# A change to a kernel

A Trainium2 kernel in raw Bass. Each change is traced through the code before it is run; then its result is given, and at the end why.

## The inputs

From the reference program:

~~~python
kernel_name = 'mk_xattn_ffn_d1_seqx_r8_6a6c9f'
~~~

The reference program's inputs, by name, type and shape:

~~~text
x: float32 [16, 256, 128]
ctx_1024: float32 [16, 1601, 128]
mask_BxS2_ik0: int32 [16, 1601]
L0_xattn_Wq: float32 [128, 128]
L0_xattn_bq: float32 [128]
L0_xattn_Wk: float32 [128, 128]
L0_xattn_bk: float32 [128]
L0_xattn_Wv: float32 [128, 128]
L0_xattn_bv: float32 [128]
L0_ffn_norm_scale: float32 [128]
L0_ffn_w_router: float32 [8, 128]
L0_ffn_w_up: float32 [8, 512, 128]
L0_ffn_w_down: float32 [8, 128, 256]
~~~

## The kernel

This version passes the check below. Parts that the changes do not touch are left out, as marked.

~~~python
from contextlib import ExitStack
import concourse.bass as bass
from concourse import mybir
F32 = mybir.dt.float32
I32 = mybir.dt.int32
# ... lines 6 to 11 stand in the diff
MASKED = -1e30
LOWEST = -3.4e38
BANK = 512
def wait(eng, sem, value):
    if not isinstance(value, int) or value > 0:
        eng.wait_ge(sem, value)
def xattn_moe(nc, x, ctx_rows, ctx_cols, mask, wq, wk_t, wv, bq, bk, bv, norm_scale, w_router_t,
              w_up_t, w_down_t, out):
    B, SQ, D = x.shape
    SK = ctx_rows.shape[1]
    E, _, H2 = w_up_t.shape
    H = H2 // 2
    QT = SQ // P
    UNITS = B * QT
    TOK = B * SQ
    KT = -(-SK // P)
    TAIL = SK - (KT - 1) * P
# ... lines 29 to 43 stand in the diff
        def sb(name, shape, dt=F32):
            return st.enter_context(nc.sbuf_tensor(name, shape, dt))
        def sem(name):
            return st.enter_context(nc.semaphore(name))
        wq_sb = sb("wq_sb", [P, D])
        wkt_sb = sb("wkt_sb", [P, D])
        wv_sb = sb("wv_sb", [P, D])
        wr_sb = sb("wr_sb", [P, E])
        wup_sb = sb("wup_sb", [P, E, H2])
        wdn_sb = sb("wdn_sb", [P, E, HC, D])
        bq_col = sb("bq_col", [P, 1])
        bk_col = sb("bk_col", [P, 1])
        bv_rows = sb("bv_rows", [P, D])
        norm_rows = sb("norm_rows", [P, D])
        ident = sb("ident", [P, P])
        spare = sb("spare", [P, 1])
        minus_half = sb("minus_half", [P, QT])
        iota_i = sb("iota_i", [P, E], I32)
        iota_f = sb("iota_f", [P, E])
        x_in = sb("x_in", [P, 2, QT, D])
        xn1 = sb("xn1", [P, 2, QT, D])
        ctx_sb = sb("ctx_sb", [P, 2, KT, D])
        ctxt_sb = sb("ctxt_sb", [P, 2, SK])
        mask_i = sb("mask_i", [B, SK], I32)
# ... lines 68 to 72 left out
        qbk = sb("qbk", [P, 2, QT])
        st1 = sb("st1", [P, QT, 6])
        mv1 = sb("mv1", [P, QT, 2])
        ve1 = sb("ve1", [P, QT])
        rstd1 = sb("rstd1", [P, QT])
# ... lines 78 to 86 left out
        x1 = sb("x1", [P, RING, D])
# ... lines 88 to 91 left out
        rstd2 = sb("rstd2", [P, 1])
        y = sb("y", [P, 2, D])
        ysq = sb("ysq", [P, D])
# ... lines 95 to 100 stand in the diff
        top_f = sb("top_f", [P, 2, 2])
# ... lines 102 to 118 stand in the diff
        ps_o = ps[:, 6, :]
        ps_misc = ps[:, 7, :]
        s_consts = sem("consts_loaded")
        s_experts = sem("experts_loaded")
        s_mbias = [sem(f"mbias_loaded{j}") for j in range(2)]
        s_x = [sem(f"x_loaded{j}") for j in range(2)]
        s_ctx = [sem(f"ctx_loaded{j}") for j in range(2)]
        s_ctxt = [sem(f"ctxt_loaded{j}") for j in range(2)]
# ... lines 127 to 138 stand in the diff
        s_attn = sem("attn_ready")
        s_xt = sem("xt_ready")
        s_qt = sem("qt_ready")
# ... lines 142 to 148 stand in the diff
        s_ot = sem("o_t_ready")
        s_xtc = sem("xt_copied")
# ... lines 151 to 156 stand in the diff
        s_max2 = sem("max2_done")
        s_ebias = sem("ebias_ready")
        s_gtc = sem("gt_copied")
# ... lines 160 to 162 left out
        s_x1 = sem("x1_ready")
# ... lines 164 to 176 left out
        s_xn2 = sem("xn2_ready")
        s_lg = sem("logits_copied")
# ... lines 179 to 181 left out
        s_topf = sem("top_f_ready")
        s_den = sem("den_ready")
        s_w1 = sem("gate1_ready")
        s_w2 = sem("gate2_ready")
        s_hot = sem("hot_ready")
# ... lines 187 to 206 stand in the diff
                b = 2 * i + j
                wait(sp, s_xn1, b - 1)
                wait(sp, s_xb, b - 1)
                sp.dma_start(x_in[:, j], x_tiles[b]).then_inc(s_x[j], 16)
                wait(sp, s_scores, QT * (b - 1))
                sp.dma_start(ctxt_sb[:, j], ctx_cols[b]).then_inc(s_ctxt[j], 16)
                if isinstance(i, int) and b == 0:
                    sp.wait_ge(s_mstore, 16)
                wait(sp, s_max, QT * (b - 1))
                sp.dma_start(mbias[:, j], mbias_dram[b].partition_broadcast(P)).then_inc(s_mbias[j], 16)
                wait(sp, s_pv, QT * (b - 1))
                sp.dma_start(ctx_sb[:, j, 0:KT - 1],
                             ctx_rows[b][0:(KT - 1) * P].rearrange("(t p) d -> p t d", p=P)).then_inc(s_ctx[j], 16)
                sp.dma_start(ctx_sb[0:TAIL, j, KT - 1], ctx_rows[b][(KT - 1) * P:SK]).then_inc(s_ctx[j], 16)
            sp.dma_start(mask_i[:], mask).then_inc(s_mask, 16)
            for dst, src in ((wq_sb[:], wq), (wkt_sb[:], wk_t), (bq_col[:], bq), (bk_col[:], bk)):
                sp.dma_start(dst, src).then_inc(s_consts, 16)
            load(0, 0)
            for dst, src in ((wv_sb[:], wv), (wr_sb[:], w_router_t), (bv_rows[:], bv.partition_broadcast(P)),
                             (norm_rows[:], norm_scale.partition_broadcast(P))):
                sp.dma_start(dst, src).then_inc(s_consts, 16)
# ... lines 228 to 246 stand in the diff
                wait(pool, s_base, QT * (b - 1))
                wait(pool, s_xn2, QT * (b - 1))
                for t in range(QT):
                    last = pool.tensor_tensor(x1[:, 2 * j + t], x_in[:, j, t], bv_rows[:], ALU.add)
                last.then_inc(s_xb, 1)
            def rstd_of_x(i, j):
                pool.wait_ge(s_ve1, 2 * i + j + 1)
                wait(pool, s_xn1, 2 * i + j)
                pool.tensor_tensor(rstd1[:], ve1[:], minus_half[:], ALU.pow).then_inc(s_rs1, 1)
            def slot(i, k):
                u = 4 * i + k
                if is_unit(u - 1):
                    pool.wait_ge(s_ve2, u)
                    wait(pool, s_y, u - 1)
                    pool.tensor_tensor(rstd2[:], ve2[:], minus_half[:, 0:1], ALU.pow).then_inc(s_rs2, 1)
                    pool.wait_ge(s_ms, u)
# ... lines 263 to 285 stand in the diff
            act.dma_start(mbias_dram, mbias_rows[:]).then_inc(s_mstore, 16)
            act.wait_ge(s_consts, N_CONSTS)
            def prep_xt(i, j):
                b = 2 * i + j
                act.wait_ge(s_xt, b + 1)
                wait(act, s_qt, b)
                act.activation(xt_sb[:], ps_misc[:, 0:SQ], ACT.Copy).then_inc(s_xtc, 1)
            def prep_qt(i, j):
                b = 2 * i + j
                act.wait_ge(s_qt, b + 1)
                wait(act, s_gt, b)
                act.activation(qt_sb[:], ps_misc[:, 0:SQ], ACT.Identity, bias=bq_col[:]).then_inc(s_qtc, 1)
            def exp_unit(i, k):
                u = 4 * i + k
                act.wait_ge(s_ebias, u + 1)
                wait(act, s_turned, GROUPS * (u - 1))
                wait(act, s_rsum, u - 3)
                act.activation(probs[:, k % 2], scores[:, k % 2], ACT.Exp, bias=ebias[:, k:k + 1], scale=SCALE,
                               accum_out=esum[:, k:k + 1]).then_inc(s_exp, 1)
            def slot(i, k):
                u = 4 * i + k
                nxt = (i, k // 2 + 1) if k < 2 else (i + 1, 0)
                prep = k % 2 == 0 and is_unit(u + 2)
                if prep:
                    prep_xt(*nxt)
                if is_unit(u):
                    wait(act, s_pv, u - 1)
                    for g in range(GROUPS - 1):
                        if g == 2 and prep:
                            prep_qt(*nxt)
                        act.wait_ge(s_turned, GROUPS * u + g + 1)
                        act.activation(probs_t[:, k % 2, g * BANK:(g + 1) * BANK], ps_turn[:, g % 2],
                                       ACT.Copy).then_inc(s_pt_act, 1)
                if is_unit(u + 1):
                    exp_unit(*((i, k + 1) if k < 3 else (i + 1, 0)))
                if is_unit(u):
                    act.wait_ge(s_pv, u + 1)
                    wait(act, s_attn, u - 1)
                    act.activation(o_t[:, k % 2], ps_o[:, 0:P], ACT.Copy).then_inc(s_ot, 1)
                if is_unit(u - 3):
                    act.wait_ge(s_sd, u - 2)
                    wait(act, s_gates, u - 4)
# ... lines 328 to 352 stand in the diff
                dve.memset(spare[:, 0:1], 0.0)
            def ln1(i, j):
                b = 2 * i + j
                dve.wait_ge(s_x[j], 16 * (i + 1))
                for t in range(QT):
                    last = dve.bn_stats(st1[:, t], x_in[:, j, t])
                last.then_inc(s_st1, 1)
                dve.wait_ge(s_st1, b + 1)
                take_waits()
                for t in range(QT):
                    last = dve.bn_aggr(mv1[:, t], st1[:, t])
                last.then_inc(s_mv1, 1)
                dve.wait_ge(s_mv1, b + 1)
                dve.tensor_scalar(ve1[:], mv1[:, :, 1], LN_EPS, None, ALU.add).then_inc(s_ve1, 1)
                dve.wait_ge(s_rs1, b + 1)
                wait(dve, s_xt, b - 1)
                for t in range(QT):
                    last = dve.tensor_scalar(xn1[:, j, t], x_in[:, j, t], mv1[:, t, 0:1], rstd1[:, t:t + 1],
                                             ALU.subtract, ALU.mult)
                last.then_inc(s_xn1, 1)
            def prep_gt(i, j):
                b = 2 * i + j
                dve.wait_ge(s_gt, b + 1)
                wait(dve, s_scores, QT * (b - 1))
                dve.tensor_copy(gt_sb[:, j], ps_misc[:, 0:SQ]).then_inc(s_gtc, 1)
                wait(dve, s_ebias, QT * (b - 1))
                dve.tensor_copy(qbk[:, j], ps_misc[:, SQ:SQ + QT]).then_inc(s_qbk, 1)
            def maximum(i, k):
# ... lines 381 to 385 left out
                wait(dve, s_exp, u - 1)
                take_waits()
                dve.tensor_tensor_reduce(out=scores[:, k % 2], in0=ps_scores[:, 0:SK], in1=mbias[:, j], scale=1.0,
                                         scalar=LOWEST, op0=ALU.add, op1=ALU.max,
# ... lines 390 to 392 left out
                dve.tensor_scalar(smax2[:, k:k + 1], smax[:, k:k + 1], c, -SCALE, ALU.add, ALU.mult).then_inc(s_max2, 1)
                dve.wait_ge(s_max2, u + 1)
                dve.scalar_tensor_tensor(ebias[:, k:k + 1], c, SCALE, smax2[:, k:k + 1], ALU.mult,
                                         ALU.add).then_inc(s_ebias, 1)
            def post(i, k, kk):
# ... lines 398 to 400 left out
                dve.reciprocal(rsum[:, r:r + 1], esum[:, r:r + 1]).then_inc(s_rsum, 1)
# ... lines 402 to 404 left out
                dve.scalar_tensor_tensor(x1[:, r], ps_o[:, 0:D], rsum[:, r:r + 1], x1[:, r], ALU.mult,
                                         ALU.add).then_inc(s_x1, 1)
            def ln2(i, kk):
                u = 4 * i + kk
                r, q = kk % 4, kk % 2
                dve.wait_ge(s_x1, u + 1)
# ... lines 411 to 415 left out
                dve.tensor_scalar(ve2[:], mv2[:, 1:2], LN_EPS, None, ALU.add).then_inc(s_ve2, 1)
                dve.wait_ge(s_rs2, u + 1)
                wait(dve, s_base, u - 1)
                dve.tensor_scalar(y[:, q], x1[:, r], mv2[:, 0:1], rstd2[:], ALU.subtract, ALU.mult).then_inc(s_y, 1)
                dve.wait_ge(s_y, u + 1)
                dve.tensor_tensor_reduce(out=ysq[:], in0=y[:, q], in1=y[:, q], scale=1.0, scalar=0.0, op0=ALU.mult,
                                         op1=ALU.add, accum_out=ss[:]).then_inc(s_ss, 1)
                dve.wait_ge(s_ss, u + 1)
# ... lines 424 to 429 stand in the diff
                q = kk % 2
                dve.wait_ge(s_logits, u + 1)
                dve.tensor_copy(logits[:], ps_misc[:, 0:E]).then_inc(s_lg, 1)
                dve.wait_ge(s_lg, u + 1)
# ... lines 434 to 438 left out
                wait(dve, s_e2, u)
                dve.tensor_tensor(sdiff[:], top[:, 1:2], top[:, 0:1], ALU.subtract).then_inc(s_sd, 1)
                dve.wait_ge(s_topi, u + 1)
                dve.tensor_copy(top_f[:, q], top_i[:, 0:2]).then_inc(s_topf, 1)
            def gates(i, kk):
                u = 4 * i + kk
# ... lines 445 to 462 stand in the diff
                if is_unit(u - 1):
                    post(i, k - 1, k - 1)
                if is_unit(u - 3):
                    route(i, k - 3)
                if is_unit(u + 1):
                    maximum(*((i, k + 1) if k < 3 else (i + 1, 0)))
                if k % 2 == 0 and is_unit(u + 2):
                    prep_gt(*nxt)
                if is_unit(u):
                    dve.wait_ge(s_turned, GROUPS * (u + 1))
                    wait(dve, s_pv, u - 1)
                    dve.tensor_copy(probs_t[0:TAIL, k % 2, (KT - 1) * P:KT * P],
                                    ps_turn[0:TAIL, (GROUPS - 1) % 2, 0:P]).then_inc(s_pt_dve, 1)
                if is_unit(u - 1):
                    ln2(i, k - 1)
                if is_unit(u - 4):
                    gates(i, k - 4)
                if k % 2 == 1 and is_unit(u + 3):
                    ln1(i + 1, k // 2)
            dve.wait_ge(s_mask, 16)
            dve.tensor_scalar(mbias_rows[:], mask_i[:], 0, MASKED, ALU.is_equal, ALU.mult).then_inc(s_mrows, 1)
            dve.wait_ge(s_iota, 1)
            ln1(0, 0)
            prep_gt(0, 0)
# ... lines 487 to 529 stand in the diff
            pe.wait_ge(s_ident, 1)
            def prep_xt(i, j, routed):
                b = 2 * i + j
                pe.wait_ge(s_xn1, b + 1)
                wait(pe, s_lg, routed)
                wait(pe, s_qbk, b)
                for t in range(QT):
                    last = pe.transpose(ps_misc[:, t * P:(t + 1) * P], xn1[:, j, t], ident[:])
                last.then_inc(s_xt, 1)
            def prep_qt(i, j):
                b = 2 * i + j
                pe.wait_ge(s_xtc, b + 1)
                pe.matmul(ps_misc[:, 0:SQ], wq_sb[:], xt_sb[:], start=True, stop=True).then_inc(s_qt, 1)
            def prep_gt(i, j):
                b = 2 * i + j
                pe.wait_ge(s_qtc, b + 1)
                pe.matmul(ps_misc[:, 0:SQ], wkt_sb[:], qt_sb[:], start=True, stop=True)
                for t in range(QT):
                    last = pe.matmul(ps_misc[:, SQ + t:SQ + t + 1], qt_sb[:, t * P:(t + 1) * P], bk_col[:],
                                     start=True, stop=True)
                last.then_inc(s_gt, 1)
            def score(i, k):
# ... lines 552 to 555 left out
                wait(pe, s_max, u)
                for c in range(0, SK, BANK):
                    n = min(BANK, SK - c)
                    last = pe.matmul(ps_scores[:, c:c + n], gt_sb[:, j, (k % 2) * P:(k % 2 + 1) * P],
                                     ctxt_sb[:, j, c:c + n], start=True, stop=True)
                last.then_inc(s_scores, 1)
            def turn(i, k, g):
# ... lines 563 to 565 left out
                if g < 2:
                    wait(pe, *((s_pt_act, 3 * u) if g == 0 else (s_pt_dve, u)))
                else:
                    pe.wait_ge(s_pt_act, 3 * u + g - 1)
                for t in range(4 * g, min(4 * g + 4, KT)):
                    n = batch_part(t)
                    last = pe.transpose(ps_turn[0:n, g % 2, (t - 4 * g) * P:(t - 4 * g + 1) * P],
                                        probs[:, k % 2, t * P:t * P + n], ident[:])
                last.then_inc(s_turned, 1)
            def times_ctx(i, k, g):
                u = 4 * i + k
                j = k // 2
                if g == 0:
                    pe.wait_ge(s_ctx[j], 32 * (i + 1))
                    wait(pe, s_x1, u)
# ... lines 581 to 584 left out
                for t in range(4 * g, min(4 * g + 4, KT)):
                    n = batch_part(t)
                    last = pe.matmul(ps_o[:, 0:P], ctx_sb[0:n, j, t], probs_t[0:n, k % 2, t * P:(t + 1) * P],
                                     start=t == 0, stop=t == KT - 1)
                if g == GROUPS - 1:
                    last.then_inc(s_pv, 1)
            def slot(i, k):
                u = 4 * i + k
                nxt = (i, k // 2 + 1) if k < 2 else (i + 1, 0)
                prep = k % 2 == 0 and is_unit(u + 2)
                if is_unit(u + 1):
                    score(*((i, k + 1) if k < 3 else (i + 1, 0)))
                if is_unit(u - 1):
                    pe.wait_ge(s_ot, u)
                    pe.matmul(ps_o[:, 0:D], o_t[:, (k - 1) % 2], wv_sb[:], start=True, stop=True).then_inc(s_attn, 1)
                if is_unit(u - 3):
                    pe.wait_ge(s_rtc, u - 2)
                    pe.matmul(ps_misc[:, 0:E], xnt[:, (k - 3) % 2], wr_sb[:], start=True, stop=True).then_inc(s_logits, 1)
                if prep:
                    prep_xt(*nxt, u - 2)
                if is_unit(u):
                    turn(i, k, 0)
                    turn(i, k, 1)
                    times_ctx(i, k, 0)
                if prep:
                    prep_qt(*nxt)
                if is_unit(u):
                    turn(i, k, 2)
                    times_ctx(i, k, 1)
                if prep:
                    prep_gt(*nxt)
                if is_unit(u):
                    turn(i, k, 3)
                    times_ctx(i, k, 2)
                    times_ctx(i, k, 3)
                if is_unit(u - 2):
                    pe.wait_ge(s_xn2, u - 1)
                    wait(pe, s_lg, u - 2)
                    if prep:
                        pe.wait_ge(s_qbk, 2 * nxt[0] + nxt[1] + 1)
                    pe.transpose(ps_misc[:, 0:P], xn2[:, (k - 2) % 2], ident[:]).then_inc(s_rt, 1)
            prep_xt(0, 0, 0)
# ... lines 627 to 676 stand in the diff
    import concourse.bacc as bacc
    from concourse.bass_utils import run_bass_kernel_spmd
# ... lines 679 to 697 left out
    aps = [nc.dram_tensor(n, a.shape, mybir.dt.from_np(a.dtype), kind="ExternalInput").ap() for n, a in arrays.items()]
    out = nc.dram_tensor("out", arrays["x"].shape, F32, kind="ExternalOutput").ap()
# ... lines 700 to 702 left out
~~~

## The check

Each version is built for the chip and then run in the instruction-level simulator with its race detector on. The run must end, and the outputs must be finite and agree with the reference within bounds. A version can fail by a data race, a semaphore race, a deadlock, NaN or inf, wrong values, a read of memory that it has not written, or a refusal by the build. The simulator fills memory that was never written with NaN and refuses most reads of bytes that still belong to an earlier tile. The race detector takes semaphore waits and drains, with what follows from them, as order. Queue order serves between TensorE's matmuls and transposes, except in the row-tile case below; on another engine it does not order a compute instruction's write after an earlier compute instruction's read, whatever the distance. It also counts as data races, when nothing orders them, two engines on one PSUM bank and 32-partition quadrant, reads included; two matmuls from different row tiles of one tiling mode into one bank and quadrant; and two Pool instructions in which different Q7 cores both read or both write the same 16 partitions, the cores being counted from each operand's start partition. A wait on an engine's compute instruction covers its earlier compute instructions. Most reads of SBUF or PSUM bytes last written under another tensor's name are refused, padding included.

## Change 1, to the kernel above

~~~diff
--- before.py
+++ after.py
@@ -6,6 +6,7 @@
 U32 = mybir.dt.uint32
 ALU = mybir.AluOpType
 ACT = mybir.ActivationFunctionType
+AX = mybir.AxisListType
 P = 128
 LN_EPS = 1e-5
 RMS_EPS = 1e-6
@@ -29,15 +30,25 @@
     GROUPS = -(-KT // 4)
     HC = H // P
     SCALE = float(D) ** -0.5
-    GT = 4
-    NG = UNITS // GT
     assert D == P and QT == 2 and B % 2 == 0 and B >= 6 and GROUPS == 4 and TAIL < P and HC == 2 and E == 8
     PAIRS = B // 2
     RING = 4
+    TOP_K = 2
+    GROUPS_D = 2
+    GU = UNITS // GROUPS_D
+    GB = TOP_K * GU + E
+    NB = GROUPS_D * GB
+    CH = 4
+    SB = 2 * CH
+    GC = GB // CH
+    SPLIT = GU // 4 + 1
+    assert GB % SB == 0 and GU % 4 == 0 and 1 < SPLIT < PAIRS - 1
     def batch_part(t):
         return P if t < KT - 1 else TAIL
     x_tiles = x.rearrange("b (t p) d -> b p t d", p=P)
     out_tiles = out.rearrange("b (t p) d -> p (b t) d", p=P)
+    rows_in = nc.dram_tensor("rows_in", [NB * P, D], F32, kind="Internal").ap()
+    rows_out = nc.dram_tensor("rows_out", [NB * P, D], F32, kind="Internal").ap()
     mbias_dram = nc.dram_tensor("mbias_dram", [B, SK], F32, kind="Internal").ap()
     st = ExitStack()
     with st:
@@ -95,6 +106,7 @@
         ss = sb("ss", [P, 1])
         rrms = sb("rrms", [P, 1])
         xn2 = sb("xn2", [P, 2, D])
+        xnt = sb("xnt", [P, 2, P])
         logits = sb("logits", [P, E])
         top = sb("top", [P, 8])
         top_i = sb("top_i", [P, 8], U32)
@@ -102,17 +114,40 @@
         sdiff = sb("sdiff", [P, 1])
         e2 = sb("e2", [P, 2, 1])
         den = sb("den", [P, 1])
-        gate = sb("gate", [P, 2])
-        hot1 = sb("hot1", [P, E])
-        hot2 = sb("hot2", [P, E])
-        xnt = sb("xnt", [P, 2, P])
-        xnt_all = sb("xnt_all", [P, TOK])
-        gates_all = sb("gates_all", [P, UNITS, E])
+        hot = sb("hot", [P, TOP_K, UNITS, E])
+        gate_all = sb("gate_all", [P, UNITS, TOP_K])
+        xn2_all = sb("xn2_all", [P, UNITS, D])
         base_all = sb("base_all", [P, UNITS, D])
-        th = sb("th", [P, 2, BANK])
-        sg = sb("sg", [P, 2, BANK])
-        h_t = sb("h_t", [P, 2, HC, BANK])
-        acc = sb("acc", [P, 2, GT, D])
+        place = sb("place", [P, TOP_K, UNITS], I32)
+        ones = sb("ones", [P, P])
+        before = sb("before", [P, P])
+        zeros = sb("zeros", [P, D])
+        keep = sb("keep", [P, E, GU])
+        count_i = sb("count_i", [P, GB], I32)
+        count_f = sb("count_f", [P, GB])
+        rows128 = sb("rows128", [P, GU])
+        chosen = sb("chosen", [P, GU, E])
+        rank = sb("rank", [P, GU, E])
+        total = sb("total", [P, E, GU])
+        upto = sb("upto", [P, E, GU])
+        filled = sb("filled", [P, E, GU])
+        blocks = sb("blocks", [P, E])
+        blocks_end = sb("blocks_end", [P, E])
+        first = sb("first", [P, E, GU])
+        spot = sb("spot", [P, GU, E])
+        spot_k = sb("spot_k", [P, TOP_K, GU, E])
+        place_f = sb("place_f", [P, TOP_K, GU])
+        past = sb("past", [P, GB, E])
+        owner_f = sb("owner_f", [P, GB])
+        owner = sb("owner", [P, NB], I32)
+        blk_x = sb("blk_x", [P, 2, CH, D])
+        blk_xt = sb("blk_xt", [P, 2, P])
+        th = sb("th", [P, 2, H])
+        sg = sb("sg", [P, 2, H])
+        hid = sb("hid", [P, 2, H])
+        hid_t = sb("hid_t", [P, 2, HC * P])
+        blk_y = sb("blk_y", [P, 2, CH, D])
+        got = sb("got", [P, GU, TOP_K, D])
         ps = st.enter_context(nc.psum_tensor("ps", [P, 8, BANK], F32))
         ps_scores = ps[:, 0:4, :].rearrange("p a b -> p (a b)")
         ps_turn = ps[:, 4:6, :]
@@ -127,12 +162,19 @@
         s_mask = sem("mask_loaded")
         s_mrows = sem("mask_bias_made")
         s_mstore = sem("mask_bias_stored")
-        s_stored = [sem(f"stored{j}") for j in range(2)]
+        s_stored = sem("stored")
+        s_cleared = sem("rows_cleared")
+        s_blk = [sem(f"block_rows_loaded{j}") for j in range(2)]
+        s_ybuf = [sem(f"result_buffer_stored{j}") for j in range(2)]
+        s_scat = [sem(f"rows_scattered{g}") for g in range(GROUPS_D)]
+        s_got = [sem(f"rows_gathered{n}") for n in range(GU)]
         s_pool = sem("pool_consts_set")
         s_ident = sem("ident_ready")
         s_xb = sem("x_plus_bv_ready")
         s_base = sem("base_ready")
-        s_xnt = sem("xnt_kept")
+        s_keep = sem("xn2_kept")
+        s_zeros = sem("zeros_set")
+        s_tables = sem("dispatch_tables_set")
         s_scores = sem("scores_ready")
         s_turned = sem("probs_turned")
         s_pv = sem("pv_done")
@@ -142,7 +184,10 @@
         s_gt = sem("gt_ready")
         s_rt = sem("rt_ready")
         s_logits = sem("logits_ready")
+        s_rank = sem("rank_ready")
+        s_bxt = sem("block_turned")
         s_up = sem("up_ready")
+        s_ht = sem("hidden_turned")
         s_down = sem("down_ready")
         s_exp = sem("exp_done")
         s_pt_act = sem("probs_t_by_act")
@@ -151,6 +196,8 @@
         s_qtc = sem("qt_copied")
         s_rtc = sem("rt_copied")
         s_e2 = sem("e2_ready")
+        s_bxc = sem("block_turned_copied")
+        s_htc = sem("hidden_turned_copied")
         s_th = sem("tanh_ready")
         s_iota = sem("iota_ready")
         s_max = sem("max_done")
@@ -187,20 +234,45 @@
         s_gates = sem("gates_ready")
         s_sg = sem("sg_ready")
         s_h = sem("h_ready")
-        s_acc = sem("acc_ready")
+        s_y2 = sem("block_result_ready")
+        s_plan = sem("dispatch_step")
+        s_rankc = sem("rank_copied")
+        s_place = sem("places_ready")
+        PLAN_STEPS = 12
+        s_owner = sem("owners_ready")
+        s_part = sem("first_choice_added")
+        s_final = sem("result_ready")
         block = st.enter_context(nc.Block())
         def is_unit(u):
             return not isinstance(u, int) or 0 <= u < UNITS
-        def slots(eng, slot):
-            for k in range(2 * QT):
+        def slots(eng, slot, between):
+            for k in range(4):
                 slot(0, k)
-            with eng.Fori(1, PAIRS - 1) as i:
-                for k in range(2 * QT):
+            with eng.Fori(1, SPLIT) as i:
+                for k in range(4):
                     slot(i, k)
-            for k in range(2 * QT):
+            between()
+            with eng.Fori(SPLIT, PAIRS - 1) as i:
+                for k in range(4):
+                    slot(i, k)
+            for k in range(4):
                 slot(PAIRS - 1, k)
             for k in range(4):
                 slot(PAIRS, k)
+        def is_block(m):
+            return not isinstance(m, int) or 0 <= m < NB
+        def steps(eng, step):
+            for k in range(SB):
+                step(0, k)
+            with eng.Fori(1, NB // SB - 1) as i:
+                for k in range(SB):
+                    step(i, k)
+            for k in range(SB):
+                step(NB // SB - 1, k)
+            for k in range(2):
+                step(NB // SB, k)
+        def shift(i, k, d, n):
+            return (i, k + d) if 0 <= k + d < n else (i + (1 if d > 0 else -1), k + d - (n if d > 0 else -n))
         @block.sync
         def _(sp):
             def load(i, j, first=False):
@@ -228,19 +300,43 @@
             load(0, 1)
             sp.dma_start(wup_sb[:], w_up_t.rearrange("e d h -> d e h")).then_inc(s_experts, 16)
             sp.dma_start(wdn_sb[:], w_down_t.rearrange("e (c p) d -> p e c d", p=P)).then_inc(s_experts, 16)
+            sp.wait_ge(s_zeros, 1)
+            sp.dma_start(rows_in.rearrange("(n p) d -> p n d", p=P),
+                         zeros[:].unsqueeze(1).broadcast_to([P, NB, D])).then_inc(s_cleared, 16)
             with sp.Fori(1, PAIRS) as i:
                 load(i, 0)
                 load(i, 1)
+            in_chunks = rows_in.rearrange("(c t p) d -> c p t d", t=CH, p=P)
+            out_chunks = rows_out.rearrange("(c t p) d -> c p t d", t=CH, p=P)
+            def load_chunk(i2, j):
+                c = 2 * i2 + j
+                wait(sp, s_bxt, CH * (c - 1))
+                sp.dma_start(blk_x[:, j], in_chunks[c]).then_inc(s_blk[j], 16)
+            def store_chunk(i2, j):
+                c = 2 * i2 + j
+                sp.wait_ge(s_y2, CH * (c + 1))
+                sp.dma_start(out_chunks[c], blk_y[:, j]).then_inc(s_ybuf[j], 16)
+            sp.wait_ge(s_scat[0], 16 * TOP_K * GU)
+            load_chunk(0, 0)
+            load_chunk(0, 1)
+            with sp.Fori(0, GC // 2 - 1) as i2:
+                for j in range(2):
+                    store_chunk(i2, j)
+                    load_chunk(i2 + 1, j)
+            sp.wait_ge(s_scat[1], 16 * TOP_K * GU)
+            with sp.Fori(GC // 2 - 1, NB // SB - 1) as i2:
+                for j in range(2):
+                    store_chunk(i2, j)
+                    load_chunk(i2 + 1, j)
+            for j in range(2):
+                store_chunk(NB // SB - 1, j)
+            for u in range(0, UNITS, 4):
+                sp.wait_ge(s_final, u + 4)
+                sp.dma_start(out_tiles[:, u:u + 4], base_all[:, u:u + 4]).then_inc(s_stored, 16)
+            sp.wait_ge(s_stored, 16 * UNITS // 4)
         N_CONSTS = 8 * 16
         @block.gpsimd
         def _(pool):
-            pool.memset(ident[:], 0.0).then_inc(s_pool, 1)
-            pool.memset(minus_half[:], -0.5).then_inc(s_pool, 1)
-            pool.iota(iota_i[:], pattern=[[1, E]], base=0, channel_multiplier=0).then_inc(s_pool, 1)
-            pool.wait_ge(s_pool, 3)
-            pool.affine_select(out=ident[:], in_=ident[:], compare_op=ALU.not_equal, fill=1.0, base=0,
-                               pattern=[[-1, P]], channel_multiplier=1).then_inc(s_ident, 1)
-            pool.tensor_copy(iota_f[:], iota_i[:]).then_inc(s_iota, 1)
             def make_xb(i, j):
                 b = 2 * i + j
                 pool.wait_ge(s_x[j], 16 * (i + 1))
@@ -263,23 +359,71 @@
                     wait(pool, s_xn2, u - 1)
                     pool.tensor_tensor(rrms[:], ms[:], minus_half[:, 0:1], ALU.pow).then_inc(s_rr, 1)
                     pool.wait_ge(s_y, u)
-                    pool.tensor_tensor(base_all[:, bass.ds(u - 1, 1)] if not isinstance(u, int) else base_all[:, u - 1:u],
+                    pool.tensor_tensor(base_all[:, bass.ds(u - 1, 1)],
                                        x1[:, (k - 1) % 4:(k - 1) % 4 + 1], y[:, (k - 1) % 2:(k - 1) % 2 + 1],
                                        ALU.add).then_inc(s_base, 1)
-                if is_unit(u - 3):
-                    pool.wait_ge(s_rtc, u - 2)
-                    pool.tensor_copy(xnt_all[:, bass.ds((u - 3) * P, P)], xnt[:, (k - 3) % 2]).then_inc(s_xnt, 1)
+                    pool.wait_ge(s_xn2, u)
+                    pool.tensor_copy(xn2_all[:, bass.ds(u - 1, 1)], xn2[:, (k - 1) % 2:(k - 1) % 2 + 1]).then_inc(s_keep, 1)
                 if k == 3 and is_unit(u + 1):
                     make_xb(i + 1, 0)
                 if k == 1 and is_unit(u):
                     make_xb(i, 1)
                 if k % 2 == 1 and is_unit(u + 3):
                     rstd_of_x(i + 1, k // 2)
+            def scatter(g, n):
+                u, c = g * GU + n // TOP_K, n % TOP_K
+                if n == 0:
+                    pool.wait_ge(s_cleared, 16)
+                    pool.wait_ge(s_place, g + 1)
+                    pool.wait_ge(s_keep, GU * (g + 1))
+                pool.indirect_dma_start(rows_in, bass.IndirectOffsetOnAxis(ap=place[:, c, u:u + 1], axis=0),
+                                        xn2_all[:, u], None).then_inc(s_scat[g], 16)
+            pool.memset(zeros[:], 0.0).then_inc(s_zeros, 1)
+            pool.memset(ident[:], 0.0).then_inc(s_pool, 1)
+            pool.memset(minus_half[:], -0.5).then_inc(s_pool, 1)
+            pool.iota(iota_i[:], pattern=[[1, E]], base=0, channel_multiplier=0).then_inc(s_pool, 1)
+            pool.wait_ge(s_pool, 3)
+            pool.affine_select(out=ident[:], in_=ident[:], compare_op=ALU.not_equal, fill=1.0, base=0,
+                               pattern=[[-1, P]], channel_multiplier=1).then_inc(s_ident, 1)
+            pool.tensor_copy(iota_f[:], iota_i[:]).then_inc(s_iota, 1)
             rstd_of_x(0, 0)
             rstd_of_x(0, 1)
+            pool.memset(ones[:], 1.0).then_inc(s_tables, 1)
+            pool.memset(keep[:], 1.0).then_inc(s_tables, 1)
+            pool.iota(count_i[:], pattern=[[1, GB]], base=0, channel_multiplier=0).then_inc(s_tables, 1)
+            pool.wait_ge(s_tables, 3)
+            pool.memset(keep[:, :, 0:1], 0.0).then_inc(s_tables, 1)
+            pool.affine_select(out=before[:], in_=ones[:], compare_op=ALU.is_gt, fill=0.0, base=0,
+                               pattern=[[1, P]], channel_multiplier=-1).then_inc(s_tables, 1)
+            pool.tensor_copy(count_f[:], count_i[:]).then_inc(s_tables, 1)
+            pool.wait_ge(s_tables, 6)
+            pool.tensor_scalar(rows128[:], count_f[:, 0:GU], float(P), None, ALU.mult).then_inc(s_tables, 1)
             pool.wait_ge(s_consts, N_CONSTS)
             make_xb(0, 0)
-            slots(pool, slot)
+            for k in range(4):
+                slot(0, k)
+            with pool.Fori(1, SPLIT) as i:
+                for k in range(4):
+                    slot(i, k)
+            sent = 0
+            for i in range(SPLIT, PAIRS + 1):
+                for k in range(4):
+                    slot(i, k)
+                    for _ in range(min(3, TOP_K * GU - sent) if 4 * i + k > 4 * SPLIT else 0):
+                        scatter(0, sent)
+                        sent += 1
+            for n in range(TOP_K * GU):
+                scatter(1, n)
+            for u in range(UNITS):
+                g, n = u // GU, u % GU
+                if n == 0:
+                    for j in range(2):
+                        pool.wait_ge(s_ybuf[j], 16 * (g + 1) * GC // 2)
+                if g:
+                    pool.wait_ge(s_final, u - GU + 1)
+                for c in range(TOP_K):
+                    pool.indirect_dma_start(got[:, n, c], None, rows_out,
+                                            bass.IndirectOffsetOnAxis(ap=place[:, c, u:u + 1], axis=0)).then_inc(s_got[n], 16)
         @block.scalar
         def _(act):
             act.wait_ge(s_mrows, 1)
@@ -328,25 +472,31 @@
                     act.activation(e2[:, (k - 3) % 2], sdiff[:], ACT.Exp).then_inc(s_e2, 1)
                 if is_unit(u - 2):
                     act.wait_ge(s_rt, u - 1)
-                    wait(act, s_xnt, u - 3)
                     wait(act, s_logits, u - 3)
                     act.activation(xnt[:, k % 2], ps_misc[:, 0:P], ACT.Copy).then_inc(s_rtc, 1)
             prep_xt(0, 0)
             prep_qt(0, 0)
             exp_unit(0, 0)
-            slots(act, slot)
-            def tanh(n, pr):
-                m = 2 * n + pr
-                act.wait_ge(s_up, m + 1)
-                wait(act, s_sg, m - 1)
-                act.activation(th[:, pr], ps[:, 2 * pr + 1], ACT.Tanh, scale=0.5).then_inc(s_th, 1)
-            def experts(i):
-                for e in range(E):
-                    for pr in range(HC):
-                        tanh(E * i + e, pr)
-            experts(0)
-            with act.Fori(1, NG) as i:
-                experts(i)
+            slots(act, slot, lambda: None)
+            def block_xt(i, k):
+                m = SB * i + k
+                act.wait_ge(s_bxt, m + 1)
+                wait(act, s_up, m - 1)
+                act.activation(blk_xt[:, k % 2], ps[:, k % 2, 0:P], ACT.Copy).then_inc(s_bxc, 1)
+            def step(i, k):
+                m = SB * i + k
+                if is_block(m + 1):
+                    block_xt(*shift(i, k, 1, SB))
+                if is_block(m):
+                    act.wait_ge(s_up, m + 1)
+                    wait(act, s_sg, m - 1)
+                    act.activation(th[:, k % 2], ps[:, 2 + k % 2, H:H2], ACT.Tanh, scale=0.5).then_inc(s_th, 1)
+                if is_block(m - 1):
+                    act.wait_ge(s_ht, m)
+                    wait(act, s_down, m - 2)
+                    act.activation(hid_t[:, (k - 1) % 2], ps[:, 4 + (k - 1) % 2, 0:HC * P], ACT.Copy).then_inc(s_htc, 1)
+            block_xt(0, 0)
+            steps(act, step)
         @block.vector
         def _(dve):
             def take_waits():
@@ -424,6 +574,7 @@
                 dve.tensor_scalar(ms[:], ss[:], 1.0 / D, RMS_EPS, ALU.mult, ALU.add).then_inc(s_ms, 1)
                 dve.wait_ge(s_rr, u + 1)
                 wait(dve, s_rt, u - 1)
+                wait(dve, s_keep, u - 1)
                 dve.scalar_tensor_tensor(xn2[:, q], y[:, q], rrms[:], norm_rows[:], ALU.mult, ALU.mult).then_inc(s_xn2, 1)
             def route(i, kk):
                 u = 4 * i + kk
@@ -445,18 +596,15 @@
                 q = kk % 2
                 dve.wait_ge(s_e2, u + 1)
                 dve.tensor_scalar(den[:], e2[:, q], 1.0, None, ALU.add).then_inc(s_den, 1)
+                dve.wait_ge(s_topf, u + 1)
+                for c in range(TOP_K):
+                    dve.tensor_scalar(hot[:, c, bass.ds(u, 1)].rearrange("p a e -> p (a e)"), iota_f[:],
+                                      top_f[:, q, c:c + 1], None, ALU.is_equal)
+                w = gate_all[:, bass.ds(u, 1)].rearrange("p a c -> p (a c)")
                 dve.wait_ge(s_den, u + 1)
-                dve.reciprocal(gate[:, 0:1], den[:]).then_inc(s_w1, 1)
+                dve.reciprocal(w[:, 0:1], den[:]).then_inc(s_w1, 1)
                 dve.wait_ge(s_w1, u + 1)
-                dve.tensor_tensor(gate[:, 1:2], gate[:, 0:1], e2[:, q], ALU.mult).then_inc(s_w2, 1)
-                dve.wait_ge(s_w2, u + 1)
-                dve.wait_ge(s_topf, u + 1)
-                dve.tensor_scalar(hot1[:], iota_f[:], top_f[:, q, 0:1], gate[:, 0:1], ALU.is_equal, ALU.mult)
-                dve.tensor_scalar(hot2[:], iota_f[:], top_f[:, q, 1:2], gate[:, 1:2], ALU.is_equal,
-                                  ALU.mult).then_inc(s_hot, 1)
-                dve.wait_ge(s_hot, u + 1)
-                dst = gates_all[:, bass.ds(u, 1)].rearrange("p a e -> p (a e)")
-                dve.tensor_tensor(dst, hot1[:], hot2[:], ALU.add).then_inc(s_gates, 1)
+                dve.tensor_tensor(w[:, 1:2], w[:, 0:1], e2[:, q], ALU.mult).then_inc(s_gates, 1)
             def slot(i, k):
                 u = 4 * i + k
                 nxt = (i, k // 2 + 1) if k < 2 else (i + 1, 0)
@@ -487,43 +635,69 @@
             maximum(0, 0)
             ln1(0, 1)
             dve.wait_ge(s_consts, N_CONSTS)
-            slots(dve, slot)
-            def hidden(n, e, pr):
-                m = 2 * n + pr
-                dve.wait_ge(s_th, m + 1)
-                dve.scalar_tensor_tensor(sg[:, pr], th[:, pr], 1.0, ps[:, 2 * pr + 1], ALU.add, ALU.mult).then_inc(s_sg, 1)
-                dve.wait_ge(s_sg, m + 1)
-                wait(dve, s_down, n - 1)
-                dve.scalar_tensor_tensor(h_t[:, e % 2, pr], sg[:, pr], 0.5, ps[:, 2 * pr], ALU.mult,
-                                         ALU.mult).then_inc(s_h, 1)
-            def combine(i, e, g2):
-                n = E * i + e
-                dve.wait_ge(s_down, n + 1)
-                if e > 0:
-                    dve.wait_ge(s_acc, GT * n)
-                for t in range(GT):
-                    tile = GT * i + t
-                    prev = acc[:, g2, t] if e else base_all[:, bass.ds(tile, 1)].rearrange("p a d -> p (a d)")
-                    w = gates_all[:, bass.ds(tile, 1)].rearrange("p a e -> p (a e)")[:, e:e + 1]
-                    dve.scalar_tensor_tensor(acc[:, g2, t], ps[:, 4 + e % 2, t * D:(t + 1) * D], w, prev, ALU.mult,
-                                             ALU.add).then_inc(s_acc, 1)
-            def experts(i, g2):
-                for e in range(E):
-                    for pr in range(HC):
-                        hidden(E * i + e, e, pr)
-                    if e:
-                        combine(i, e - 1, g2)
-                combine(i, E - 1, g2)
-            def pair(ii):
-                for g2 in range(2):
-                    wait(dve, s_stored[g2], 16 * ii)
-                    if g2 == 0:
-                        dve.wait_ge(s_base, UNITS)
-                        dve.wait_ge(s_gates, UNITS)
-                    experts(2 * ii + g2, g2)
-            pair(0)
-            with dve.Fori(1, NG // 2) as ii:
-                pair(ii)
+            def dispatch(g):
+                us = slice(g * GU, (g + 1) * GU)
+                done = [g * PLAN_STEPS]
+                def then(instruction):
+                    done[0] += 1
+                    instruction.then_inc(s_plan, 1)
+                    dve.wait_ge(s_plan, done[0])
+                if g == 0:
+                    dve.wait_ge(s_tables, 7)
+                dve.wait_ge(s_gates, (g + 1) * GU)
+                then(dve.tensor_tensor(chosen[:], hot[:, 0, us], hot[:, 1, us], ALU.add))
+                dve.wait_ge(s_rank, g + 1)
+                dve.tensor_copy(rank[:].rearrange("p u e -> p (u e)"), ps_misc[:, 0:GU * E])
+                then(dve.tensor_copy(total[:], ps_misc[:, GU * E:2 * GU * E].rearrange("p (u e) -> p e u", e=E)))
+                then(dve.tensor_tensor_scan(flat(upto), flat(keep), flat(total), 0.0, ALU.mult, ALU.add))
+                then(dve.tensor_tensor(filled[:], upto[:, :, GU - 1:GU].broadcast_to([P, E, GU]),
+                                       rows128[:].unsqueeze(1).broadcast_to([P, E, GU]), ALU.is_gt))
+                then(dve.tensor_reduce(blocks[:], filled[:], AX.X, ALU.add))
+                then(dve.tensor_tensor_scan(blocks_end[:], ones[:, 0:E], blocks[:], 0.0, ALU.mult, ALU.add))
+                dve.tensor_tensor(past[:], blocks_end[:].unsqueeze(1).broadcast_to([P, GB, E]),
+                                  count_f[:].unsqueeze(2).broadcast_to([P, GB, E]), ALU.is_le)
+                then(dve.tensor_tensor(blocks[:], blocks_end[:], blocks[:], ALU.subtract))
+                dve.tensor_reduce(owner_f[:], past[:], AX.X, ALU.add)
+                then(dve.tensor_tensor(first[:], upto[:], total[:], ALU.subtract))
+                then(dve.scalar_tensor_tensor(first[:], blocks[:].unsqueeze(2).broadcast_to([P, E, GU]), float(P), first[:],
+                                              ALU.mult, ALU.add))
+                dve.tensor_scalar(owner[:, g * GB:(g + 1) * GB], owner_f[:], E - 1.0, None, ALU.min).then_inc(s_owner, 1)
+                then(dve.tensor_tensor(spot[:], rank[:], first[:].rearrange("p e u -> p u e"), ALU.add))
+                for c in range(TOP_K):
+                    last = dve.tensor_tensor(spot_k[:, c], hot[:, c, us], spot[:], ALU.mult)
+                then(last)
+                then(dve.tensor_reduce(place_f[:], spot_k[:], AX.X, ALU.add))
+                dve.tensor_scalar(place[:, :, us], place_f[:], float(g * GB * P), None, ALU.add).then_inc(s_place, 1)
+                assert done[0] == (g + 1) * PLAN_STEPS
+            def flat(t):
+                return t[:].rearrange("p a b -> p (a b)")
+            slots(dve, slot, lambda: dispatch(0))
+            dispatch(1)
+            def step(i, k):
+                m = SB * i + k
+                if is_block(m - 2):
+                    i2, k2 = shift(i, k, -2, SB)
+                    dve.wait_ge(s_down, m - 1)
+                    if k2 % CH == 0:
+                        wait(dve, s_ybuf[k2 // CH], 16 * i2)
+                    dve.tensor_copy(blk_y[:, k2 // CH, k2 % CH], ps[:, 6 + k % 2, 0:D]).then_inc(s_y2, 1)
+                if is_block(m):
+                    dve.wait_ge(s_th, m + 1)
+                    dve.scalar_tensor_tensor(sg[:, k % 2], th[:, k % 2], 1.0, ps[:, 2 + k % 2, H:H2], ALU.add,
+                                             ALU.mult).then_inc(s_sg, 1)
+                    dve.wait_ge(s_sg, m + 1)
+                    wait(dve, s_ht, m - 1)
+                    dve.scalar_tensor_tensor(hid[:, k % 2], sg[:, k % 2], 0.5, ps[:, 2 + k % 2, 0:H], ALU.mult,
+                                             ALU.mult).then_inc(s_h, 1)
+            steps(dve, step)
+            for u in range(UNITS):
+                g, n = u // GU, u % GU
+                dve.wait_ge(s_got[n], 16 * TOP_K * (g + 1))
+                dve.scalar_tensor_tensor(base_all[:, u], got[:, n, 0], gate_all[:, u, 0:1], base_all[:, u], ALU.mult,
+                                         ALU.add).then_inc(s_part, 1)
+                dve.wait_ge(s_part, u + 1)
+                dve.scalar_tensor_tensor(base_all[:, u], got[:, n, 1], gate_all[:, u, 1:2], base_all[:, u], ALU.mult,
+                                         ALU.add).then_inc(s_final, 1)
         @block.tensor
         def _(pe):
             pe.wait_ge(s_consts, N_CONSTS)
@@ -627,50 +801,57 @@
             prep_qt(0, 0)
             prep_gt(0, 0)
             score(0, 0)
-            slots(pe, slot)
-            def up(i, e):
-                n = E * i + e
-                for pr in range(HC):
-                    wait(pe, s_h, 2 * (n - 1) + pr + 1)
-                    for half in range(2):
-                        c = half * H + pr * P
-                        last = pe.matmul(ps[:, 2 * pr + half], wup_sb[:, e, c:c + P],
-                                         xnt_all[:, bass.ds(i * BANK, BANK)], start=True, stop=True)
-                    last.then_inc(s_up, 1)
-            def down(i, e):
-                n = E * i + e
-                pe.wait_ge(s_h, 2 * (n + 1))
-                wait(pe, s_acc, GT * (n - 1))
-                for t in range(GT):
+            def rank_rows(g):
+                pe.wait_ge(s_plan, g * PLAN_STEPS + 1)
+                pe.wait_ge(s_lg, (g + 1) * GU)
+                pe.wait_ge(s_rtc, (g + 1) * GU)
+                rows = chosen[:].rearrange("p u e -> p (u e)")
+                pe.matmul(ps_misc[:, 0:GU * E], before[:], rows, start=True, stop=True)
+                pe.matmul(ps_misc[:, GU * E:2 * GU * E], ones[:], rows, start=True, stop=True).then_inc(s_rank, 1)
+            slots(pe, slot, lambda: rank_rows(0))
+            rank_rows(1)
+            def turn_block(i, k):
+                m = SB * i + k
+                if k % CH == 0:
+                    pe.wait_ge(s_blk[k // CH], 16 * (i + 1))
+                wait(pe, s_bxc, m - 1)
+                pe.transpose(ps[:, k % 2, 0:P], blk_x[:, k // CH, k % CH], ident[:]).then_inc(s_bxt, 1)
+            def owner_of(m):
+                return pe.value_load(owner[0:1, bass.ds(m, 1)], min_val=0, max_val=E - 1)
+            def step(i, k):
+                m = SB * i + k
+                if is_block(m + 1):
+                    turn_block(*shift(i, k, 1, SB))
+                if is_block(m):
+                    e = owner_of(m)
+                    pe.wait_ge(s_bxc, m + 1)
+                    wait(pe, s_h, m - 1)
+                    pe.matmul(ps[:, 2 + k % 2], blk_xt[:, k % 2], wup_sb[:, bass.ds(e, 1)].rearrange("p a h -> p (a h)"),
+                              start=True, stop=True).then_inc(s_up, 1)
+                if is_block(m - 1):
+                    pe.wait_ge(s_h, m)
+                    wait(pe, s_htc, m - 2)
                     for c in range(HC):
-                        last = pe.matmul(ps[:, 4 + e % 2, t * D:(t + 1) * D], h_t[:, e % 2, c, t * P:(t + 1) * P],
-                                         wdn_sb[:, e, c], start=c == 0, stop=c == HC - 1)
-                last.then_inc(s_down, 1)
-            def experts(i):
-                for e in range(E):
-                    up(i, e)
-                    if e:
-                        down(i, e - 1)
-                down(i, E - 1)
+                        last = pe.transpose(ps[:, 4 + (k - 1) % 2, c * P:(c + 1) * P], hid[:, (k - 1) % 2, c * P:(c + 1) * P],
+                                            ident[:])
+                    last.then_inc(s_ht, 1)
+                if is_block(m - 2):
+                    e = owner_of(m - 2)
+                    pe.wait_ge(s_htc, m - 1)
+                    wait(pe, s_y2, m - 3)
+                    for c in range(HC):
+                        last = pe.matmul(ps[:, 6 + k % 2, 0:D], hid_t[:, k % 2, c * P:(c + 1) * P],
+                                         wdn_sb[:, bass.ds(e, 1), c].rearrange("p a d -> p (a d)"),
+                                         start=c == 0, stop=c == HC - 1)
+                    last.then_inc(s_down, 1)
             pe.wait_ge(s_experts, 32)
-            pe.wait_ge(s_xnt, UNITS)
             pe.wait_ge(s_max, UNITS)
             pe.wait_ge(s_pt_dve, UNITS)
             pe.wait_ge(s_pt_act, 3 * UNITS)
-            experts(0)
-            with pe.Fori(1, NG) as i:
-                experts(i)
-        @block.sync
-        def _(sp):
-            def store(ii):
-                for g2 in range(2):
-                    g = 2 * ii + g2
-                    sp.wait_ge(s_acc, GT * E * (g + 1))
-                    sp.dma_start(out_tiles[:, bass.ds(g * GT, GT)], acc[:, g2]).then_inc(s_stored[g2], 16)
-            with sp.Fori(0, NG // 2) as ii:
-                store(ii)
-            for g2 in range(2):
-                sp.wait_ge(s_stored[g2], 16 * (NG // 2))
+            pe.wait_ge(s_x1, UNITS)
+            pe.wait_ge(s_owner, GROUPS_D)
+            turn_block(0, 0)
+            steps(pe, step)
 def kernel(x, ctx_1024, mask_BxS2_ik0, L0_xattn_Wq, L0_xattn_bq, L0_xattn_Wk, L0_xattn_bk, L0_xattn_Wv,
            L0_xattn_bv, L0_ffn_norm_scale, L0_ffn_w_router, L0_ffn_w_up, L0_ffn_w_down):
     import numpy as np
~~~

### Trace

1. The diff, hunk by hunk.
- Constants: `GU = UNITS // 2`, `GB = 2*GU + 8`, `NB`, `CH = 4`, `SB = 8`, `SPLIT = GU // 4 + 1`; DRAM `rows_in` and `rows_out`.
- SBUF: `xnt` moves; `hot`, `gate_all`, `xn2_all`, `place`, the planning tables, `blk_*`, `hid*` and `got` are new; `xnt_all`, `gates_all`, `acc` and `h_t` go.
- Semaphores: `s_cleared`, `s_blk`, `s_ybuf`, `s_scat`, `s_got`, `s_keep`, `s_tables`, `s_rank`, `s_plan`, `s_rankc`, `s_place`, `s_owner` and others.
- `slots` takes `between`, called after trip `SPLIT-1`; `steps` drives the block phase.
- SP: zero fill of `rows_in`, chunk loads and stores, final output.
- Pool: tables, `xn2_all` copy, scatters, gathers.
- ACT: the `s_xnt` wait goes; block copies and tanh are added.
- DVE: `s_keep` wait in `ln2`, new `gates`, `dispatch`, `step`, combine.
- PE: `rank_rows` into `ps_misc` (bank 7), block `step` in banks 0 to 7.

2. Where the split falls. With `SPLIT = GU//4 + 1`, the last slot before `between` has u = 4·SPLIT − 1 = GU + 3, with k = 3. In that slot DVE runs `gates` of unit GU − 1, so `s_gates` reaches GU. The wait `dve.wait_ge(s_gates, (g + 1) * GU)` with g = 0 can therefore be met before `dispatch(0)` goes on.

3. Can the plan deadlock there? DVE issues `chosen` as step 1 of `s_plan`, then waits `s_rank`. PE `rank_rows(0)` waits `s_plan` 1, `s_lg` GU and `s_rtc` GU. The last two come from slots already issued: `route` of unit GU in slot GU+3 gives `s_lg` GU+1. Pool begins scatters only when `4 * i + k > 4 * SPLIT` and waits `s_place` 1, which DVE produces in the dispatch before its slot GU+4. No cycle shows.

4. What stands in `ps_misc` when `rank_rows(0)` starts? In PE slot u = GU+3 the last instruction is `pe.transpose(ps_misc[:, 0:P], xn2[:, (k - 2) % 2], ident[:]).then_inc(s_rt, 1)` for unit u−2 = GU+1, which takes `s_rt` to GU+2. Its reader is ACT: `act.wait_ge(s_rt, u - 1)`, then `act.activation(xnt[:, k % 2], ps_misc[:, 0:P], ACT.Copy).then_inc(s_rtc, 1)`, which takes `s_rtc` to u−1 = GU+2. The next PE instruction that writes is `pe.matmul(ps_misc[:, 0:GU * E], before[:], rows, ...)`. Its wait is `pe.wait_ge(s_rtc, (g + 1) * GU)`, that is GU, two short of GU+2.

5. Does another wait carry `s_rtc` GU+2? The logits matmul of slot GU+3 waits `s_rtc` u−2 = GU+1, still one short. `s_plan` 1 comes from DVE after its slot GU+3. The printed lines of that slot wait, among others, `s_logits` GU+1, `s_turned`, `s_e2` at most GU, and in `ln2` Pool results for units through GU+2; nothing there follows the transpose at `s_rt` GU+2 or the ACT copy at the end of its slot. `ln2` of unit GU+2 asks only `s_rt` GU+1. Some DVE lines are left out, but a wait on `s_rtc` GU+2 there would be foreign to what they prepare. So PE's rank write and ACT's read of bank 7, same quadrants, are unordered. The Trainium skill's PSUM page says a TensorE write and a ScalarE read on one bank and quadrant at once is a collision, and that the hardware neither arbitrates nor stalls.

6. Is the rank result itself safe until DVE copies it? DVE reads with `dve.tensor_copy(rank[:]..., ps_misc[:, 0:GU * E])` and the `total` copy, the second incrementing `s_plan` to 2. On PE, slot u = GU+4 follows `rank_rows(0)` at once:
- `score` of unit GU+5 waits `s_max` GU+5, and that maximum (of unit GU+4) was issued by DVE in slot GU+3, before the dispatch. Its pair was prepared in slot GU+2. Its other lines are left out.
- `pe.wait_ge(s_ot, u)` asks GU+4, from ACT slot GU+3.
- `pe.wait_ge(s_rtc, u - 2)` asks GU+2, from the same ACT slot.
- Then `pe.matmul(ps_misc[:, 0:E], ..., wr_sb[:], ...)` writes columns 0 to 7.

No printed wait there asks for `s_plan` 2. The name `s_rankc = sem("rank_copied")` is created, but no printed line increments or waits on it. The logits write and the DVE reads of the ranks are unordered: a second race in bank 7, able to destroy rank columns as well.

7. The same at g = 1. All slots are over: the last transpose is of unit UNITS−1, so `s_rtc` ends at 2·GU, exactly the wait, and `s_lg` likewise. After `rank_rows(1)`, PE waits `s_owner` 2, which DVE issues after the plan steps that cover both copies. This site is ordered. The shortage belongs to the mid-stream call only, where two extra transposes are already in flight.

8. The planning tables. `before` keeps ones where column exceeds partition, so `before.T @ rows` counts earlier rows. `keep` gets zeros at each expert's first unit after `s_tables` 3, and DVE waits 7. `chosen` is rewritten for g = 1 only after `s_rank` 1, which follows both matmuls. `then` waits each dependent step, and unincremented copies are covered by the next step's wait. Step counts: chosen, total, scan, filled, blocks, end, subtract, first, first again, spot, last, place_f; twelve, as asserted.

9. Row traffic. `rows_in` is cleared before scatters by `pool.wait_ge(s_cleared, 16)`. Scatter g = 0 also waits `s_keep` GU. SP loads group 0 after `16 * TOP_K * GU` on `s_scat[0]`, and group 1 chunks after `s_scat[1]`: the first loop's final load is chunk pair GC/2−1, still group 0. GB divisible by 8 makes the pairs whole. Gathers wait both `s_ybuf` at 16·(g+1)·GC/2, which matches half the group's chunks on each buffer.

10. Block phase banks. Transposes use banks 0–1, up 2–3, turned hidden 4–5, down 6–7. At m the up write waits `s_h` m−1, covering both DVE reads of that bank two steps earlier and ACT's tanh through `s_th`. Down for block m−2 waits `s_y2` m−3, counting through block m−4, the same bank. `turn_block` for block b waits `s_bxc` b−1, again two back. These close, as do `s_x1` and `s_max` for banks 6 and 0–3.

11. Combine. `base_all` is updated after `s_got[n]`, with `s_part` between the two adds. `got` is refilled for g = 1 after `s_final` u−GU+1. Output stores wait `s_final` u+4. These close.

12. Forecast. No build refusal or earlier stall is visible. The first fault met is at the mid-stream `rank_rows(0)`: its `s_rtc` GU wait leaves ACT's copy of unit GU+1 unordered against the matmul. Close behind, the logits of slot GU+4 are unordered against DVE's rank copies. Both are missing orders on PSUM bank 7, so the race detector should report a data race before any value comparison.

Verdict before the run: it fails with a data race (chance of passing: 4 in 100).

### Result

The version failed with a data race.

~~~text
PsumBankConflict: PSUM bank conflict (core 0): PE WRITE(ps) and the earlier Activation READ(ps) both use PSUM bank 7, partitions 0-31, and nothing orders them: the earlier instruction is Activation instruction #159 and engine PE is only synchronized with Activation instructions through #155.
Prior Instruction I-1296 : ACT Activation wait:S[logits_ready]>=R[Activation_tmp_1142] out=[dt.float32@xnt_set+128:[[256, 128], [1, 128]]] in=[dt.float32@ps_set+3584:[[4096, 128], [1, 128]], 0, 1, 0] func=ActivationFunctionType.Copy  update:S[rt_copied]++1
Current Instruction I-4121 :  PE Matmult wait:S[rt_copied]>=16 out=[dt.float32@ps_set+3584:[[4096, 128], [1, 128]]] in=[dt.float32@chosen_set:[[128, 128], [1, 128]], dt.float32@before_set:[[128, 128], [1, 128]]] start_tensor_calc=True stop_tensor_calc=True tile_size=(128, 128) tile_position=(0, 0) 
~~~

## Trying a fix

Step 4 found it: PE I-4121 waits `rt_copied` 16, GU, while ACT I-1296, the bank 7 `xnt` copy, still lies ahead; slot GU+3 ends at 18. Step 6's unordered rank copies share the bank, so PE must also wait for plan step 2.

~~~diff
--- before.py
+++ after.py
@@ -805,8 +805,9 @@
                 pe.wait_ge(s_plan, g * PLAN_STEPS + 1)
                 pe.wait_ge(s_lg, (g + 1) * GU)
-                pe.wait_ge(s_rtc, (g + 1) * GU)
+                pe.wait_ge(s_rtc, min((g + 1) * GU + 2, UNITS))
                 rows = chosen[:].rearrange("p u e -> p (u e)")
                 pe.matmul(ps_misc[:, 0:GU * E], before[:], rows, start=True, stop=True)
                 pe.matmul(ps_misc[:, GU * E:2 * GU * E], ones[:], rows, start=True, stop=True).then_inc(s_rank, 1)
+                pe.wait_ge(s_plan, g * PLAN_STEPS + 2)
             slots(pe, slot, lambda: rank_rows(0))
             rank_rows(1)
~~~

The first wait becomes 18 mid-stream and stays 32 at the end, both reachable from transposes already issued. The second holds PE until both DVE copies out of bank 7 are done, and DVE needs only `s_rank` for them, so no cycle forms. The counts of the block phase, the scatters and the gathers recount as closed. What remains is a fault in a left-out line or one that the first race hid. Chance of passing: 85 in 100.

The patched version passed the check.

The pass confirms both waits together: PE's rank write follows ACT's copy, and the logits follow DVE's two rank reads; neither wait was run alone, and nothing was run on a chip. The patch cures the fault. Its second wait also holds `score` and the `wv_sb` matmul, which use other banks, giving up that overlap; at g = 1 the `s_owner` wait covers it. "still lies ahead" is false of the run: the message calls the read "earlier", only unordered.

## Why change 1 failed

The rule, from the Trainium skill's PSUM page and the check: accesses by two engines to one PSUM bank and quadrant need an order, reads included. Before the change the next writer after a slot's last transpose was the following slot's logits matmul, whose `pe.wait_ge(s_rtc, u - 2)` counts ACT's copy of that transpose.

A chip may be harmed: the skill says the bank is not arbitrated and colliding reads mostly return wrong data. If the matmul came first, the code shows ACT would copy rank counts as `xnt`.

The trace in hindsight. The forecast before the run was right. Steps 4 and 5 decided it, and both hold. Recounted: `4·SPLIT − 1` is 19, the plan has 12 steps, and slot 19's logits matmul waits `s_rtc` 17. Step 6's second race was not shown by a run, since the check stopped at the first; its code argument holds, and the patched version orders that pair by the added `s_plan` wait. Steps 5 and 6 lean lightly on left-out DVE and score lines; the message confirms step 5's conclusion. The failing run bore out step 3 as far as the rank matmul. The pass of the patched version supports the rest of it, and steps 7 to 11, whose lines the patch leaves alone except for the waits in `rank_rows`.

To carry over. When work on a shared PSUM bank is inserted in the middle of a software pipeline, set its waits by the newest unit already in flight on that bank and quadrant, not only by the units whose data it needs, and order the next writer there after the inserted result is read.
